# A change to a kernel

A Trainium2 kernel in raw Bass. Each change is traced through the code before it is run; then its result is given, and at the end why.

## The inputs

The reference program's inputs, by name, type and shape:

~~~text
L0_attn_hidden_states: float32 [1, 1024, 256]
L0_attn_ln1_w: float32 [256]
L0_attn_W_in: float32 [256, 770]
L0_attn_conv_w: float32 [4, 512]
L0_attn_conv_b: float32 [512]
L0_attn_dt_bias: float32 [2]
L0_attn_A_log: float32 [2]
L0_attn_D: float32 [2]
L0_attn_norm_w: float32 [256]
L0_attn_W_out: float32 [256, 256]
L0_attn_ln2_w: float32 [256]
L0_attn_w1: float32 [256, 1024]
L0_attn_w3: float32 [256, 1024]
L0_attn_w2: float32 [1024, 256]
L0_ffn_factors: float32 [8, 256, 256]
L0_ffn_bias: float32 [256]
L1_attn_W_Q: float32 [32, 256, 64]
L1_attn_W_K: float32 [8, 256, 64]
L1_attn_W_V: float32 [8, 256, 64]
L1_attn_W_O: float32 [8, 64, 256]
L1_ffn_gate_w: float32 [8, 256]
L1_ffn_w1: float32 [8, 704, 256]
L1_ffn_w3: float32 [8, 704, 256]
L1_ffn_w2: float32 [8, 256, 704]
~~~

## The kernel

This version passes the check below. Parts that the changes do not touch are left out, as marked.

~~~python
from contextlib import ExitStack
import numpy as np
import concourse.bass as bass
from concourse import mybir
F32 = mybir.dt.float32
F32R = mybir.dt.float32r
BF16 = mybir.dt.bfloat16
I32 = mybir.dt.int32
U32 = mybir.dt.uint32
ALU = mybir.AluOpType
ACT = mybir.ActivationFunctionType
AX_X = mybir.AxisListType.X
P = 128
T = 1024
TT = T // P
D = 256
KD = D // P
GT = 4
GROUPS = TT // GT
GW = GT * P
EPS = 1e-5
H_SSD = 2
N_IN = 770
CONV_BLOCKS = 4
TAPS = 4
FF = 1024
FB = FF // P
RANK = 8
HEADS = 8
DH = 64
QH = 32 // HEADS
QKV = HEADS * DH
QB = QKV // P
E = 8
I = 704
IH = I // 2
IB = (I + P - 1) // P
ILAST = I - (IB - 1) * P
TOP = 2
TILES_MAX = TOP * T // P + E - 1
SLOT_TILES = E * TT + 1
SLOT_W = D + 4
MASK = -1.0e30
C_LN1, C_NORM, C_LN2, C_CONVW, C_CONVB, C_DTB, C_ALOG, C_D = 0, 2, 4, 6, 22, 26, 28, 30
N_SMALL = 32
C_IDENT, C_LE, C_GT, C_LT, C_ONES, C_NEGS, C_NEGA, C_IOTA = 0, 128, 256, 384, 512, 640, 768, 896
C_TOKEN = C_IOTA + 24
N_CONST = C_TOKEN + TT + 1
def build(nc, x_in, small_in, const_in, w_in, w_out, f_w13, f_w2, factors, ffn_bias, wq, wk, wv, wo,
          gate, m_w1, m_w3, m_w2, m_w2t, out):
    slots_in = nc.dram_tensor("expert_in", [SLOT_TILES * P, SLOT_W], F32, kind="Internal").ap()
    with ExitStack() as ctx:
        def sb(name, cols, dt=F32):
            return ctx.enter_context(nc.sbuf_tensor(name, [P, cols], dt))
        def sem(name):
            return ctx.enter_context(nc.semaphore(name))
        def view(tensor, start, *dims):
            n = int(np.prod(dims))
            a = tensor[:, start:start + n]
            if len(dims) == 2:
                return a.rearrange("p (a b) -> p a b", a=dims[0])
            if len(dims) == 3:
                return a.rearrange("p (a b c) -> p a b c", a=dims[0], b=dims[1])
            return a
        def overlay(name, below, cols):
            with nc.sbuf_tensor(name + "_below", [P, below], F32):
                with nc.sbuf_tensor(name, [P, cols], F32R) as t:
                    return t
        K_AT = 2 * E * KD * I - HEADS * T
# ... lines 70 to 72 left out
        mid = sb("mid", E * IB * D)
# ... lines 74 to 89 left out
        ew3 = view(early, E * KD * I, E, KD * I)
# ... lines 91 to 97 left out
        decays = view(mid, at, 2, 4 * P); at += 8 * P
        mt = view(mid, at, 2, H_SSD * P); at += 4 * P
        ce = view(mid, at, 2, H_SSD * P); at += 4 * P
        sq = view(mid, at, 2, H_SSD * P); at += 4 * P
        state = view(mid, at, 2, H_SSD, P); at += 2 * H_SSD * P
        assert at <= E * IB * D
        qT = view(mid, 0, QB, T)
        v_sb = view(mid, 2 * QB * T, TT, QKV)
        ew2 = view(mid, 0, E, IB * D)
        work = sb("work", 7 * 1024)
        zT = view(work, 5120, QB, P)
        wo_sb = view(work, 6144, QB, D)
        sgate = [view(work, 0, GW), view(work, GW, GW)]
        at = 0
        xs = view(work, at, 2, SLOT_W); at += 2 * SLOT_W
        eg = view(work, at, 2, IH); at += I
        ea = view(work, at, 2, I); at += 2 * I
        eaT = view(work, at, 2, IB, P); at += 2 * IB * P
        ey = view(work, at, 2, D); at += 2 * D
        assert at <= 7 * 1024
# ... lines 118 to 152 left out
        slot_i_t = sb("slot_i", TOP * TT, U32); slot_i = view(slot_i_t, 0, TT, TOP)
        ecmp = view(bias_sb, 0, 24, E)
        eid_f = bias_sb[:, 216:240]
        eid = sb("eid", 24, I32)
        region = sb("region", 24, I32)
        dest = top_i_t[:, 0:24]
        w_first, w_second = bias_sb[:, 0:24], bias_sb[:, 24:48]
        dest_now = slot_i_t[:, 0:2]
        w_now = rs_t[:, 0:2]
        q_split = view(overlay("q_split", 2 * TT * D + KD * T - HEADS * P, HEADS * P), 0, HEADS, P)
        with nc.sbuf_tensor("rows", [P, 2 * TT * D + KD * T + TT * SLOT_W], F32) as rows_t:
            x = view(rows_t, 0, TT, D)
            xn_t = rows_t[:, TT * D:2 * TT * D]
            xn = view(xn_t, 0, TT, D)
            hT_t = rows_t[:, 2 * TT * D:2 * TT * D + KD * T]
            hT = view(hT_t, 0, KD, T)
            slot_rows = view(rows_t, 2 * TT * D + KD * T, TT, SLOT_W); hh = slot_rows[:, :, 0:D]
        routed_T = view(work, 5632, 2, KD * P)
        probs = [work[:, b * 1024:(b + 1) * 1024] for b in range(3)] + [hT_t[:, 0:1024]]
        pT = [work[:, 3072:4096], work[:, 4096:5120], xn_t[:, 0:1024], xn_t[:, 1024:2048]]
        split_t = sb("split", 4 * KD * I, F32R)
        split_w = [[view(split_t, (w * 2 + part) * KD * I, KD, I) for part in range(2)] for w in range(2)]
        xsT_t = sb("xsT", 4 * D, F32R)
        xsT = [[view(xsT_t, (2 * part + b) * D, KD, P) for b in range(2)] for part in range(2)]
        ps = ctx.enter_context(nc.psum_tensor("ps", [P, 8, 512], F32))
        s_x = [sem(f"x_loaded{g}") for g in range(GROUPS)]
        s_ident = sem("identity_loaded")
# ... lines 180 to 183 left out
        s_e13, s_e2 = sem("expert_w13_loaded"), sem("expert_w2_loaded")
# ... lines 185 to 187 left out
        s_var, s_rstd, s_hh, s_tr, s_hT = (sem(n) for n in (
            "variance", "rstd", "normalised", "transposed", "feature_major"))
# ... lines 190 to 198 left out
        s_yv, s_yr = sem("y_variance"), sem("y_rstd")
        s_wn = sem("wout_scaled")
        s_mo, s_r2 = sem("mixer_out"), sem("mixer_residual")
        s_xr = sem("x_plus_residual")
        s_gu, s_sg, s_fa, s_fo, s_x1 = (sem(n) for n in (
            "ffn_gate_up", "ffn_silu", "ffn_act", "ffn_out", "x1"))
        s_fsum, s_wqsum = sem("factors_summed"), sem("wq_summed")
        s_xb, s_mx, s_x2 = sem("x_plus_bias"), sem("mixing"), sem("x2")
        s_qkv, s_qa, s_qd = sem("qkv"), sem("qkv_scalar"), sem("qkv_vector")
        s_kdup, s_qhi, s_qs = sem("k_hi_on_both_halves"), sem("q_hi"), sem("q_split")
        s_sc, s_max, s_pr, s_pt, s_pT, s_pv = (sem(n) for n in (
            "scores", "row_max", "exponentials", "probs_transposed", "pT", "attended"))
        s_pinv, s_pn = sem("sum_reciprocal"), sem("probs_normalised")
        s_zT, s_ao, s_x3 = sem("zT"), sem("attn_out"), sem("x3")
        s_rT, s_rTc, s_lg, s_lmax, s_lexp, s_chosen, s_cnt = (sem(n) for n in (
            "routed_transposed", "routed_T", "logits", "logit_max", "logit_exp", "chosen", "counts"))
        s_slots, s_scat, s_table, s_dest = sem("slots"), sem("scattered"), sem("tile_table"), sem("destinations")
        s_now, s_idle = sem("slot_tails_ready"), sem("pool_waited")
        s_xs = [sem(f"slot_tile_loaded{b}") for b in range(2)]
# ... lines 218 to 227 left out
        FILLS = GROUPS * 12
        def is_k(q):
            return 4 <= q % 12 < 8
        def scalar_fills(q):
            return sum(is_k(i) or i % 2 == 0 for i in range(q + 1))
        def vector_fills(q):
            return sum(is_k(i) or i % 2 == 1 for i in range(q + 1))
        def qv_dst(q):
            g, j = divmod(q, 12)
            if j < 4:
                return qT[:, j, g * GW:(g + 1) * GW], float(DH) ** -0.5
            return v_sb[:, g * GT + j - 8, :], 1.0
        def k_parts(q):
            g, j = divmod(q, 12)
            c = slice(g * GW, (g + 1) * GW)
            for h in range(2):
                half, other = slice(h * DH, (h + 1) * DH), slice((1 - h) * DH, (2 - h) * DH)
                n = 2 * (j - 4) + h
                yield half, k_hi[half, n, c], k_hi[other, n, c], k_lo[half, j - 4, c]
        block = ctx.enter_context(nc.Block())
        PH_MIX, PH_FFN, PH_FAC, PH_ATT, PH_MOE = range(5)
        IN_FILLS = [(g, fb) for g in range(GROUPS) for fb in range(2, 6)] + [(g, fb) for g in range(GROUPS)
                                                                            for fb in range(2)]
        LAST = TILES_MAX - 1
        @block.sync
        def _(sp):
# ... lines 254 to 273 left out
            sp.dma_start(wo_sb, wo.rearrange("(c p) n -> p c n", p=P)).then_inc(s_wo, 16)
            sp.wait_ge(s_qa, scalar_fills(FILLS - 1))
            sp.wait_ge(s_qd, vector_fills(FILLS - 1))
            early_w3 = (K_AT - E * KD * I) // (KD * I)
            for e in range(E):
                sp.dma_start(ew1[:, e], m_w1[:, e]).then_inc(s_e13, 16)
            for e in range(early_w3):
                sp.dma_start(ew3[:, e], m_w3[:, e]).then_inc(s_e13, 16)
            sp.dma_start(out[T:, :], pad[:, 0:D]).then_inc(s_out, 16)
            for t in range(TT - 1):
                sp.wait_ge(s_x3, t + 1)
                sp.dma_start(out[t * P:(t + 1) * P, :], x[:, t, :]).then_inc(s_out, 16)
            sp.wait_ge(s_sc, TT * HEADS)
            for e in range(early_w3, E):
                sp.dma_start(ew3[:, e], m_w3[:, e]).then_inc(s_e13, 16)
            below_v = 2 * QB * T // (IB * D)
            for e in range(below_v):
                sp.dma_start(ew2[:, e, 0:(IB - 1) * D], m_w2[:, e]).then_inc(s_e2, 16)
            sp.wait_ge(s_x3, TT)
            sp.dma_start(out[(TT - 1) * P:T, :], x[:, TT - 1, :]).then_inc(s_out, 16)
            def load_slots(i, b):
                tile = nc.sync.value_load(region[0:1, bass.ds(i, 1)], min_val=0, max_val=SLOT_TILES - 1)
                sp.dma_start(xs[:, b], slots_in[bass.ts(tile, P), :]).then_inc(s_xs[b], 16)
            sp.wait_ge(s_table, 1)
            sp.wait_ge(s_scat, TOP * TT * 16)
            for b in range(2):
                load_slots(b, b)
            for e in range(below_v, E):
                sp.dma_start(ew2[:, e, 0:(IB - 1) * D], m_w2[:, e]).then_inc(s_e2, 16)
            sp.dma_start(mid[0:ILAST, :].rearrange("p (e r) -> p e r", e=E)[:, :, (IB - 1) * D:],
                         m_w2t).then_inc(s_e2, 16)
            with sp.Fori(0, LAST // 2 - 1) as j:
                for b in range(2):
                    sp.wait_ge(s_ext, 2 * j + b + 1)
                    sp.wait_ge(s_dest, 2 * j + b + 1)
                    load_slots(2 * j + b + 2, b)
            sp.wait_ge(s_ext, LAST - 1)
            sp.wait_ge(s_dest, LAST - 1)
            load_slots(LAST, 0)
            sp.wait_ge(s_eys, 16 * TILES_MAX)
        @block.gpsimd
        def _(pool):
            n_pool = [0]
            def link(ins):
                n_pool[0] += 1
                ins.then_inc(s_pool, 1)
                pool.wait_ge(s_pool, n_pool[0])
            nc.gpsimd.memset(mhalf[:, :], -0.5).then_inc(s_pool0, 1)
            nc.gpsimd.memset(xpad[:, :, 0:TAPS - 1], 0.0).then_inc(s_pool0, 1)
            pool.wait_ge(s_pool0, 2)
            nc.gpsimd.memset(pad[:, 0:D], 0.0)
            nc.gpsimd.memset(pad[:, D + 1:D + 2], -1.0)
            nc.gpsimd.memset(pad[:, D + 2:], 0.0)
            def by_head(a):
                return a.rearrange("p (h l) -> p h l", h=H_SSD)
            def along(a):
                return a.unsqueeze(2).broadcast_to([P, H_SSD, P])
            def rstds(ph, g):
                pool.wait_ge(s_var, GROUPS * ph + g + 1)
                c = slice(g * GT, (g + 1) * GT)
                nc.gpsimd.tensor_tensor(rstd[:, c], veps[:, c], mhalf[:, c], ALU.pow).then_inc(s_rstd, 1)
                if ph == PH_MIX:
                    pool.wait_ge(s_var2, g + 1)
                    nc.gpsimd.tensor_tensor(rstd2[:, c], veps2[:, c], mhalf[:, c],
                                            ALU.pow).then_inc(s_rstd2, 1)
            for g in range(GROUPS):
                rstds(PH_MIX, g)
            pool.wait_ge(s_const, 16)
            nc.gpsimd.tensor_copy(pad[:, D:D + 1], cst[:, C_TOKEN + TT:C_TOKEN + TT + 1]).then_inc(s_pad, 1)
            pool.wait_ge(s_fac, 16)
            for r in range(1, RANK):
# ... lines 345 to 368 left out
            pool.wait_ge(s_yv, 1)
            nc.gpsimd.tensor_tensor(rstd2[:, :], veps2[:, :], mhalf[:, :], ALU.pow).then_inc(s_yr, 1)
            for g in range(GROUPS):
                rstds(PH_FFN, g)
            for t in range(TT):
                pool.wait_ge(s_r2, t + 1)
                nc.gpsimd.tensor_tensor(x[:, t, :], x[:, t, :], xn[:, t, :], ALU.add).then_inc(s_xr, 1)
            pool.wait_ge(s_wq, 16)
            for r in range(1, QH):
# ... lines 378 to 380 left out
            ins.then_inc(s_wqsum, 1)
            pool.wait_ge(s_gate, 32)
            for g in range(GROUPS):
                rstds(PH_FAC, g)
                for t in range(g * GT, (g + 1) * GT):
                    pool.wait_ge(s_hh, TT * PH_FAC + t + 1)
                    nc.gpsimd.tensor_tensor(x[:, t, :], x[:, t, :], bias_sb[:, :], ALU.add).then_inc(s_xb, 1)
            for g in range(GROUPS):
                rstds(PH_ATT, g)
            pool.wait_ge(s_rstd, GROUPS * PH_MOE)
            copies = 0
            for q in range(FILLS):
                if is_k(q):
                    pool.wait_ge(s_qa, scalar_fills(q))
                    for half, hi, hi_other, lo in k_parts(q):
                        nc.gpsimd.tensor_copy(hi_other, hi).then_inc(s_kdup, 1)
                        copies += 1
                        pool.wait_ge(s_kdup, copies)
            def split_queries(m):
                i, pair = divmod(m, HEADS // 2)
                if m >= HEADS // 2:
                    pool.wait_ge(s_sc, 2 * (m - HEADS // 2) + 2)
                for h in range(2):
                    half, other = slice(h * DH, (h + 1) * DH), slice((1 - h) * DH, (2 - h) * DH)
                    nc.gpsimd.tensor_copy(q_split[half, 2 * pair + h, :],
                                          qT[half, pair, i * P:(i + 1) * P]).then_inc(s_qhi, 1)
                pool.wait_ge(s_qhi, 2 * m + 2)
                for h in range(2):
                    half, other = slice(h * DH, (h + 1) * DH), slice((1 - h) * DH, (2 - h) * DH)
                    nc.gpsimd.tensor_tensor(q_split[other, 2 * pair + h, :], qT[half, pair, i * P:(i + 1) * P],
                                            q_split[half, 2 * pair + h, :].bitcast(F32), ALU.subtract).then_inc(s_qs, 1)
                    pool.wait_ge(s_qs, 2 * m + h + 1)
            pool.wait_ge(s_padded, (E + 1) * 16)
            pool.wait_ge(s_qd, vector_fills(FILLS - 1))
            for m in range(HEADS // 2):
                split_queries(m)
            for i in range(TT + 2):
                if i + 1 < TT:
                    for pair in range(2):
                        split_queries((i + 1) * HEADS // 2 + pair)
                if i >= 2:
                    t = i - 2
                    pool.wait_ge(s_slots, t + 1)
# ... lines 424 to 427 left out
                if 1 <= i <= TT:
                    t = i - 1
                    pool.wait_ge(s_var, GROUPS * PH_MOE + t + 1)
                    nc.gpsimd.tensor_tensor(rstd[:, t:t + 1], veps[:, t:t + 1], mhalf[:, t:t + 1],
                                            ALU.pow).then_inc(s_rstd, 1)
                    pool.wait_ge(s_rstd, GROUPS * PH_MOE + t + 1)
                if i + 1 < TT:
                    if i >= 2:
# ... lines 436 to 438 left out
            def return_rows(i, b, first=False):
                pool.wait_ge(s_eyc, i + 1)
                if not first:
                    pool.wait_ge(s_eys, 16 * i)
                    pool.wait_ge(s_idle, i)
                nc.gpsimd.tensor_tensor(rstd2[:, 0:1], mhalf[:, 0:1], mhalf[:, 0:1], ALU.mult).then_inc(s_idle, 1)
                nc.gpsimd.indirect_dma_start(
                    out=out, out_offset=bass.IndirectOffsetOnAxis(ap=dest_now[:, b:b + 1], axis=0),
                    in_=ey[:, b], in_offset=None, compute_op=ALU.add).then_inc(s_eys, 16)
# ... lines 448 to 455 left out
        def _(act):
            n_act = [0]
            def link(ins):
                n_act[0] += 1
                ins.then_inc(s_act, 1)
                act.wait_ge(s_act, n_act[0])
            def feature_major(ph, g, scale_col=None):
                act.wait_ge(s_tr, GROUPS * ph + g + 1)
                for k in range(KD):
                    dst = hT[:, k, g * GW:(g + 1) * GW]
                    if scale_col is None:
                        last = nc.scalar.copy(dst, ps[:, k, :])
                    else:
                        last = nc.scalar.activation(dst, ps[:, k, :], ACT.Copy,
                                                    scale=small[:, scale_col + k:scale_col + k + 1])
                last.then_inc(s_hT, 1)
# ... lines 472 to 492 left out
            def convolved(g):
                for c in range(CONV_BLOCKS):
                    act.wait_ge(s_conv, g * 12 + 8 + c + 1)
                    a = cv[:, c, g * GW:(g + 1) * GW]
                    nc.scalar.activation(a, a, ACT.Silu).then_inc(s_xbc, 1)
# ... lines 498 to 512 left out
            def squares(c):
                act.wait_ge(s_yg, c + 1)
                if c >= 2:
                    act.wait_ge(s_ss, c - 1)
                nc.scalar.activation(sq[:, c % 2].rearrange("p (h l) -> p h l", h=H_SSD),
                                     yg[:, :, c * P:(c + 1) * P], ACT.Square).then_inc(s_sq, 1)
            for c in range(TT):
                b = c % 2
                act.wait_ge(s_front_tr, c + 1)
                if c >= 2:
                    act.wait_ge(s_st, c - 1)
                nc.scalar.copy(tok[:, b], ps[:, 0, 0:2 * P]).then_inc(s_tok, 1)
                act.wait_ge(s_front_seg, c + 1)
                nc.scalar.activation(decays[:, b], ps[:, 2, :], ACT.Exp).then_inc(s_exp, 1)
# ... lines 527 to 537 left out
            for g in range(GROUPS):
                feature_major(PH_FAC, g)
            feature_major(PH_ATT, 0)
            for q in range(FILLS):
                if q == 10:
                    feature_major(PH_ATT, 1)
                if is_k(q):
                    act.wait_ge(s_qkv, q + 1)
                    for half, hi, hi_other, lo in k_parts(q):
                        last = nc.scalar.copy(hi, ps[half, 2 + q % 6, :])
                    last.then_inc(s_qa, 1)
                elif q % 2 == 0:
                    act.wait_ge(s_qkv, q + 1)
                    dst, scale = qv_dst(q)
                    nc.scalar.activation(dst, ps[:, 2 + q % 6, :], ACT.Copy, scale=scale).then_inc(s_qa, 1)
            def attend(u):
                i, n = divmod(u, HEADS)
                w = (i + 1) * P
                act.wait_ge(s_max, u + 1)
                if u >= 4:
                    act.wait_ge(s_pt, u - 3)
                src = ps[:, 2 * (u % 2):2 * (u % 2) + 2, :].rearrange("p a b -> p (a b)")[:, 0:w]
                nc.scalar.activation(probs[u % 4][:, 0:w], src, ACT.Exp, bias=nmax[:, u:u + 1],
                                     accum_out=psums[:, u:u + 1]).then_inc(s_pr, 1)
            def probs_feature_major(u):
                w = (u // HEADS + 1) * P
                act.wait_ge(s_pt, u + 1)
                if u >= 4:
                    act.wait_ge(s_pv, u // 2 - 1)
                nc.scalar.copy(pT[u % 4][:, 0:w],
                               ps[:, 4:6, :].rearrange("p a b -> p (a b)")[:, 0:w]).then_inc(s_pT, 1)
            def z_feature_major(i):
                act.wait_ge(s_pv, (i + 1) * HEADS // 2)
                if i >= 1:
                    act.wait_ge(s_ao, i)
                nc.scalar.copy(zT.rearrange("p a b -> p (a b)"), ps[:, 6 + i % 2, :]).then_inc(s_zT, 1)
            def routed_feature_major(i):
                act.wait_ge(s_rT, i + 1)
                if i >= 2:
                    act.wait_ge(s_lg, i - 1)
                nc.scalar.copy(routed_T[:, i % 2], ps[:, 6 + i % 2, 0:D]).then_inc(s_rTc, 1)
            def logits_exp(i):
                act.wait_ge(s_lmax, i + 1)
                nc.scalar.activation(prob_e[:, i, :], ps[:, 6 + i % 2, D:D + E], ACT.Exp, bias=rs[0][:, i:i + 1],
                                     accum_out=rs[1][:, i:i + 1]).then_inc(s_lexp, 1)
            for u in range((TT + 1) * HEADS + 5):
                if u >= 2 * HEADS and u % HEADS == 0:
                    routed_feature_major(u // HEADS - 2)
                if u >= 2 * HEADS and u % HEADS == 2:
                    logits_exp(u // HEADS - 2)
                if 3 <= u < TT * HEADS + 3:
                    probs_feature_major(u - 3)
                if u < TT * HEADS:
                    attend(u)
                if HEADS <= u < (TT + 1) * HEADS and u % HEADS == 4:
                    z_feature_major(u // HEADS - 1)
            def expert_silu(i):
                act.wait_ge(s_eg, i + 1)
                act.wait_ge(s_ea, i)
                nc.scalar.activation(eg, ps[:, 0:2, 0:IH], ACT.Silu).then_inc(s_esg, 1)
            def expert_aT(i, b):
                act.wait_ge(s_eat, i + 1)
                nc.scalar.copy(eaT[:, b, 0:4, :].rearrange("p a b -> p (a b)"), ps[:, 4, :]).then_inc(s_eaa, 1)
            def expert_y(i, b, first=False):
                act.wait_ge(s_ey, i + 1)
                act.wait_ge(s_now, i + 1)
                if not first:
                    act.wait_ge(s_eys, 16 * (i - 1))
                nc.scalar.activation(ey[:, b], ps[:, 6, 0:D], ACT.Copy, scale=w_now[:, b:b + 1]).then_inc(s_eyc, 1)
            def weights_hi(e, w):
                nc.scalar.copy(split_w[w][0].rearrange("p k n -> p (k n)").unsqueeze(1),
                               (ew1, ew3)[w][:, bass.ds(e, 1), :]).then_inc(s_whi[w], 1)
            def expert_of(i):
                return nc.scalar.value_load(eid[0:1, bass.ds(i, 1)], min_val=0, max_val=E - 1)
            def slot_tile_hi(i, b):
                act.wait_ge(s_ext, i + 1)
                nc.scalar.copy(xsT[0][b], ps[:, 7, 0:D].rearrange("p (k t) -> p k t", k=KD)).then_inc(s_xhi, 1)
            def next_weights(i, first=False):
                if first:
                    act.wait_ge(s_eg, 1)
                    nc.scalar.activation(eg, ps[:, 0:2, 0:IH], ACT.Silu).then_inc(s_esg, 1)
                else:
                    expert_silu(i)
                e = expert_of(i + 1)
                weights_hi(e, 0)
                act.wait_ge(s_eu, i + 1)
                nc.scalar.copy(idle_act[:, 0:1], mhalf[:, 0:1])
                weights_hi(e, 1)
            act.wait_ge(s_table, 1)
            act.wait_ge(s_e13, 2 * E * 16)
            act.wait_ge(s_out, (TT + 1) * 16)
            act.wait_ge(s_lg, TT)
# ... lines 630 to 636 left out
            def body(i, b, first=False):
                slot_tile_hi(i + 2, b)
                expert_aT(i, b)
                next_weights(i + 1)
                expert_y(i, b, first)
# ... lines 642 to 653 left out
        def _(dve):
            n_dve = [0]
            def link(ins):
                n_dve[0] += 1
                ins.then_inc(s_dve, 1)
                dve.wait_ge(s_dve, n_dve[0])
            V = nc.vector
# ... lines 661 to 680 left out
            def normalise(ph, src, g):
                dve.wait_ge(s_rstd, GROUPS * ph + g + 1)
                for t in range(g * GT, (g + 1) * GT):
                    if ph > 0:
                        dve.wait_ge(s_tr, GROUPS * (ph - 1) + g + 1)
                    if ph == PH_FFN:
                        V.tensor_scalar(hh[:, t, :], src[:, t, :], rstd[:, t:t + 1], None,
                                        ALU.mult).then_inc(s_hh, 1)
                    else:
                        V.tensor_scalar(hh[:, t, :], src[:, t, :], mv[:, t, 0:1], rstd[:, t:t + 1],
                                        ALU.subtract, ALU.mult).then_inc(s_hh, 1)
# ... lines 692 to 694 left out
            for g in range(GROUPS):
                c = slice(g * GT, (g + 1) * GT)
                dve.wait_ge(s_rstd, g + 1)
                link(V.tensor_tensor(veps2[:, c], rstd[:, c], rstd[:, c], ALU.mult))
                link(V.tensor_tensor(veps2[:, c], veps2[:, c], mv[:, c, 1], ALU.mult))
# ... lines 700 to 720 left out
            def row(c):
                return small[:, c:c + H_SSD].unsqueeze(1).broadcast_to([P, TT, H_SSD])
# ... lines 723 to 725 left out
            V.scalar_tensor_tensor(dts_t[:, 48:64], dts_t[:, 96:112], -1.0, dts_t[:, 96:112], ALU.mult,
                                   ALU.min).then_inc(s_dtv, 1)
            def convolve(g):
                dve.wait_ge(s_evac, (g + 1) * CONV_BLOCKS)
                for k in range(TAPS - 1):
                    for c in range(CONV_BLOCKS):
                        if k:
                            dve.wait_ge(s_conv, (g * (TAPS - 1) + k - 1) * CONV_BLOCKS + c + 1)
                        a = cv[:, c, g * GW:(g + 1) * GW]
                        V.scalar_tensor_tensor(a, xpad[:, c, k + g * GW:k + (g + 1) * GW],
                                               small[:, C_CONVW + 4 * c + k:C_CONVW + 4 * c + k + 1], a,
                                               ALU.mult, ALU.add).then_inc(s_conv, 1)
# ... lines 738 to 758 left out
            def masked(c):
                b = c % 2
                dve.wait_ge(s_front_g, c + 1)
                dve.wait_ge(s_exp, c + 1)
                if c >= 2:
                    dve.wait_ge(s_y, c - 1)
                for h in range(H_SSD):
                    last = V.scalar_tensor_tensor(
                        mt[:, b, h * P:(h + 1) * P], ps[:, 1, h * P:(h + 1) * P], dts[0][:, c, h:h + 1],
                        decays[:, b, h * P:(h + 1) * P], ALU.mult, ALU.mult)
                last.then_inc(s_mt, 1)
# ... lines 770 to 794 left out
            def mixer_residual(g):
                for t in range(g * GT, (g + 1) * GT):
                    dve.wait_ge(s_mo, t + 1)
                    V.scalar_tensor_tensor(xn[:, t, :], ps[:, 5 + t % 2, 0:D], rstd2[:, t:t + 1], xn[:, t, :],
                                           ALU.mult, ALU.add).then_inc(s_r2, 1)
            def swiglu(g):
                for f in range(FB):
                    q = g * FB + f
                    dve.wait_ge(s_sg, q + 1)
                    V.tensor_tensor(ffn_a[g][:, f, :], sgate[q % 2], ps[:, 4 + q % 2, :],
                                    ALU.mult).then_inc(s_fa, 1)
            def residual(g, ready, base, done):
                for t in range(g * GT, (g + 1) * GT):
                    dve.wait_ge(ready, t + 1)
                    dve.wait_ge(base, t + 1)
                    V.tensor_tensor(x[:, t, :], x[:, t, :], ps[:, 6 + t % 2, 0:D], ALU.add).then_inc(done, 1)
# ... lines 811 to 830 left out
            for q in range(FILLS):
                if is_k(q):
                    dve.wait_ge(s_qa, scalar_fills(q))
                    for half, hi, hi_other, lo in k_parts(q):
                        last = V.tensor_tensor(lo, ps[half, 2 + q % 6, :], hi.bitcast(F32), ALU.subtract)
                    last.then_inc(s_qd, 1)
                elif q % 2:
                    dve.wait_ge(s_qkv, q + 1)
                    dst, scale = qv_dst(q)
                    V.tensor_scalar(dst, ps[:, 2 + q % 6, :], scale, None, ALU.mult).then_inc(s_qd, 1)
            def row_max(u):
                w = (u // HEADS + 1) * P
                dve.wait_ge(s_sc, u + 1)
                src = ps[:, 2 * (u % 2):2 * (u % 2) + 2, :].rearrange("p a b -> p (a b)")[:, 0:w]
                V.tensor_reduce(nmax[:, u:u + 1], src, AX_X, ALU.max, negate=True).then_inc(s_max, 1)
            def normalised(u):
                w = (u // HEADS + 1) * P
                dve.wait_ge(s_pr, u + 1)
                V.reciprocal(pinv[:, u:u + 1], psums[:, u:u + 1]).then_inc(s_pinv, 1)
                dve.wait_ge(s_pinv, u + 1)
                V.tensor_scalar(probs[u % 4][:, 0:w], probs[u % 4][:, 0:w], pinv[:, u:u + 1], None,
                                ALU.mult).then_inc(s_pn, 1)
            def add_attention(i):
                dve.wait_ge(s_ao, i + 1)
                V.tensor_tensor(x[:, i, :], x[:, i, :], ps[:, 6 + i % 2, 0:D], ALU.add).then_inc(s_x3, 1)
            iota_e = iota[:, 0:E].unsqueeze(1).broadcast_to([P, TOP, E])
            def route_variance(t):
                dve.wait_ge(s_x3, t + 1)
                link(V.bn_stats(stats[:, t, :], x[:, t, :]))
                link(V.bn_aggr(mv[:, t, :], stats[:, t, :]))
                V.tensor_scalar(veps[:, t:t + 1], mv[:, t, 1:2], EPS, None, ALU.add).then_inc(s_var, 1)
            def route_normalise(t):
                dve.wait_ge(s_rstd, GROUPS * PH_MOE + t + 1)
                V.tensor_scalar(hh[:, t, :], x[:, t, :], mv[:, t, 0:1], rstd[:, t:t + 1],
                                ALU.subtract, ALU.mult).then_inc(s_hh, 1)
            def route_max(t):
                dve.wait_ge(s_lg, t + 1)
                V.tensor_reduce(rs[0][:, t:t + 1], ps[:, 6 + t % 2, D:D + E], AX_X, ALU.max,
                                negate=True).then_inc(s_lmax, 1)
# ... lines 870 to 885 left out
            def route_slots(t):
                dve.wait_ge(s_cnt, t + 1)
                before = ps[:, 6 + t % 2, D + E:D + 2 * E]
                totals = ps[:, 6 + t % 2, D + 2 * E:D + 3 * E]
                V.tensor_tensor(rank_e[:, t, :], base_e[:, t, :], before, ALU.add)
                link(V.tensor_tensor(base_e[:, t + 1, :], base_e[:, t, :], totals, ALU.add))
                link(V.tensor_tensor(slot_e[:, t], onehot[:, t],
                                     rank_e[:, t, :].unsqueeze(1).broadcast_to([P, TOP, E]), ALU.mult))
                link(V.tensor_reduce(slot_f[:, t, :], slot_e[:, t], AX_X, ALU.add))
                V.tensor_copy(slot_i[:, t, :], slot_f[:, t, :]).then_inc(s_slots, 1)
# ... lines 896 to 926 left out
            V.tensor_scalar(region[:, :], first_tile, float(SLOT_TILES - 1), None, ALU.min)
            V.tensor_scalar(eid[:, :], eid_f, float(E - 1), None, ALU.min).then_inc(s_table, 1)
            def expert_act(i, b):
                dve.wait_ge(s_esg, i + 1)
                dve.wait_ge(s_eu, i + 1)
                V.tensor_tensor(ea[:, b].rearrange("p (a c) -> p a c", a=2), eg, ps[:, 2:4, 0:IH],
                                ALU.mult).then_inc(s_ea, 1)
            def expert_xT(i, b):
                dve.wait_ge(s_xhi, i + 1)
                V.tensor_tensor(xsT[1][b], ps[:, 7, 0:D].rearrange("p (k t) -> p k t", k=KD), xsT[0][b].bitcast(F32),
                                ALU.subtract).then_inc(s_exT, 1)
                now = bass.ds(i, 1)
                V.tensor_copy(dest[:, now], xs[:, b, D:D + 1])
                V.tensor_scalar(w_first[:, now], xs[:, b, D + 1:D + 2], eid_f[:, now], xs[:, b, D + 2:D + 3],
                                ALU.is_equal, ALU.mult)
                V.tensor_scalar(w_second[:, now], xs[:, b, D + 1:D + 2], eid_f[:, now], xs[:, b, D + 3:D + 4],
                                ALU.not_equal, ALU.mult).then_inc(s_dest, 1)
            def weights_lo(i, w, e):
                dve.wait_ge(s_whi[w], i + 1)
                hi, lo = (a.rearrange("p k n -> p (k n)").unsqueeze(1) for a in split_w[w])
                V.tensor_tensor(lo, (ew1, ew3)[w][:, bass.ds(e, 1), :], hi.bitcast(F32),
                                ALU.subtract).then_inc(s_wlo[w], 1)
            def expert_of(i):
                return nc.vector.value_load(eid[0:1, bass.ds(i, 1)], min_val=0, max_val=E - 1)
            def slot_tails(i, b, first=False):
                dve.wait_ge(s_dest, i + 1)
                if not first:
                    dve.wait_ge(s_eys, 16 * (i - 1))
                now = bass.ds(i, 1)
                V.tensor_copy(dest_now[:, b:b + 1], dest[:, now])
                V.tensor_tensor(w_now[:, b:b + 1], w_first[:, now], w_second[:, now], ALU.add).then_inc(s_now, 1)
            def expert_aT(i, b):
                dve.wait_ge(s_eat, i + 1)
                V.tensor_copy(eaT[:, b, 4, :], ps[:, 5, 0:P])
                V.tensor_copy(eaT[0:ILAST, b, 5, :], ps[0:ILAST, 5, P:2 * P]).then_inc(s_ead, 1)
            dve.wait_ge(s_table, 1)
            e = expert_of(0)
# ... lines 964 to 971 left out
            def body(i, b, first=False):
                e = expert_of(i + 2)
                expert_xT(i + 2, b)
                expert_aT(i, b)
                slot_tails(i, b, first)
                expert_act(i + 1, 1 - b)
                for w in range(2):
                    weights_lo(i + 2, w, e)
# ... lines 980 to 991 left out
        def _(pe):
            mm = nc.tensor.matmul
            def transposes(ph, g):
                if ph or g:
                    pe.wait_ge(s_hT, GROUPS * ph + g)
                for t in range(g * GT, (g + 1) * GT):
                    pe.wait_ge(s_hh, TT * ph + t + 1)
                    for k in range(KD):
                        last = nc.tensor.transpose(ps[:, k, (t % GT) * P:(t % GT + 1) * P],
                                                   hh[:, t, k * P:(k + 1) * P], ident)
                last.then_inc(s_tr, 1)
# ... lines 1003 to 1065 left out
            def square_sum(c):
                pe.wait_ge(s_sq, c + 1)
                for h in range(H_SSD):
                    last = mm(ps[:, 7, c:c + 1], sq[:, c % 2, h * P:(h + 1) * P], ones[:, 0:1],
                              start=(h == 0), stop=(h == 1))
                last.then_inc(s_ss, 1)
# ... lines 1072 to 1090 left out
            for g in range(GROUPS):
                pe.wait_ge(s_hT, GROUPS * PH_FFN + g + 1)
                for f in range(FB):
                    q = g * FB + f
# ... lines 1095 to 1111 left out
            for t in range(TT):
                if t == GT:
                    transposes(PH_FAC, 1)
                if t % GT == 0:
                    pe.wait_ge(s_hT, GROUPS * PH_FAC + t // GT + 1)
                pe.wait_ge(*((s_x1, TT - 1 + t) if t < 2 else (s_x2, t - 1)))
                for k in range(KD):
# ... lines 1119 to 1124 left out
            for q in range(GROUPS * 12):
# ... lines 1126 to 1128 left out
                if j == 0:
                    pe.wait_ge(s_hT, GROUPS * PH_ATT + g + 1)
                if q == 4:
                    pe.wait_ge(s_x2, TT)
                if q >= 6:
                    if is_k(q - 6) or q % 2:
                        pe.wait_ge(s_qd, vector_fills(q - 6))
                    else:
                        pe.wait_ge(s_qa, scalar_fills(q - 6))
                for k in range(KD):
                    bank = ps[:, 2 + q % 6, :]
                    if j < 8:
                        w = wq_sum if j < 4 else wk_sb
                        last = mm(bank, w[:, k, (j % 4) * P:(j % 4 + 1) * P], hT[:, k, g * GW:(g + 1) * GW],
                                  start=(k == 0), stop=(k == KD - 1))
                    else:
                        t = g * GT + j - 8
                        last = mm(bank, hT[:, k, t * P:(t + 1) * P], wv_sb[:, k, :],
                                  start=(k == 0), stop=(k == KD - 1))
                last.then_inc(s_qkv, 1)
            pe.wait_ge(s_qa, scalar_fills(FILLS - 1))
            pe.wait_ge(s_qd, vector_fills(FILLS - 1))
            pe.wait_ge(s_kdup, GROUPS * HEADS)
            def scores(u):
                i, n = divmod(u, HEADS)
                half = slice(64 * (n % 2), 64 * (n % 2) + 64)
                if u >= 2:
                    pe.wait_ge(s_pr, u - 1)
                pe.wait_ge(s_qs, 2 * (u // 2) + 2)
                for a in range(i // 4 + 1):
                    w = min((i + 1) * P - a * 512, 512)
                    mm(ps[:, 2 * (u % 2) + a, 0:w], q_split[:, n, :], k_hi[:, n, a * 512:a * 512 + w],
                       start=True, stop=False)
                    mm(ps[:, 2 * (u % 2) + a, 0:w], q_split[half, n, :], k_lo[half, n // 2, a * 512:a * 512 + w],
                       start=False, stop=(a < i // 4))
                c = (i % 4) * P
                mm(ps[:, 2 * (u % 2) + i // 4, c:c + P], ident_b[:, :], neg_a[:, :],
                   start=False, stop=True).then_inc(s_sc, 1)
            def probs_transposed(u):
                i, n = divmod(u, HEADS)
                pe.wait_ge(s_pn, u + 1)
                if u >= 1:
                    pe.wait_ge(s_pT, u)
                for j in range(i + 1):
                    last = nc.tensor.transpose(ps[:, 4 + j // 4, (j % 4) * P:(j % 4 + 1) * P],
                                               probs[u % 4][:, j * P:(j + 1) * P], ident)
                last.then_inc(s_pt, 1)
            def attended(m):
                i, pair = divmod(m, HEADS // 2)
                pe.wait_ge(s_pT, 2 * m + 2)
                if pair == 0 and i >= 2:
                    pe.wait_ge(s_slots, i - 1)
                for j in range(i + 1):
                    for h in range(2):
                        n = 2 * pair + h
                        last = mm(ps[h * DH:(h + 1) * DH, 6 + i % 2, pair * P:(pair + 1) * P],
                                  v_sb[:, j, n * DH:(n + 1) * DH], pT[(2 * m + h) % 4][:, j * P:(j + 1) * P],
                                  start=(j == 0), stop=(j == i))
                last.then_inc(s_pv, 1)
            def attention_out(i):
                pe.wait_ge(s_zT, i + 1)
                for c in range(QB):
                    last = mm(ps[:, 6 + i % 2, 0:D], zT[:, c, :], wo_sb[:, c, :], start=(c == 0), stop=(c == QB - 1))
                last.then_inc(s_ao, 1)
            pe.wait_ge(s_wo, 16)
            def route_transposed(i):
                pe.wait_ge(s_hh, TT * PH_MOE + i + 1)
                for k in range(KD):
                    last = nc.tensor.transpose(ps[:, 6 + i % 2, k * P:(k + 1) * P], hh[:, i, k * P:(k + 1) * P], ident)
                last.then_inc(s_rT, 1)
            def route_logits(i):
                pe.wait_ge(s_rTc, i + 1)
                for k in range(KD):
                    last = mm(ps[:, 6 + i % 2, D:D + E], routed_T[:, i % 2, k * P:(k + 1) * P], gate_sb[:, k, :],
                              start=(k == 0), stop=(k == KD - 1))
                last.then_inc(s_lg, 1)
            def route_counts(i):
                pe.wait_ge(s_chosen, i + 1)
                mm(ps[:, 6 + i % 2, D + E:D + 2 * E], lt_m, chosen[:, i, :], start=True, stop=True)
                mm(ps[:, 6 + i % 2, D + 2 * E:D + 3 * E], ones, chosen[:, i, :], start=True, stop=True).then_inc(s_cnt, 1)
            pe.wait_ge(s_gate, 32)
            for u in range((TT + 1) * HEADS + 4):
                if u < TT * HEADS:
                    scores(u)
                if 3 <= u < TT * HEADS + 3:
                    probs_transposed(u - 3)
                if HEADS <= u < (TT + 1) * HEADS and u % HEADS == 5:
                    attention_out(u // HEADS - 1)
                if HEADS <= u < (TT + 1) * HEADS and u % HEADS == 7:
                    route_transposed(u // HEADS - 1)
                if u >= 2 * HEADS and u % HEADS == 0:
                    route_logits(u // HEADS - 2)
                if u >= 2 * HEADS and u % HEADS == 3:
                    route_counts(u // HEADS - 2)
                if 4 <= u < TT * HEADS + 4 and u % 2:
                    attended((u - 4) // 2)
            def expert_x(i, b):
                pe.wait_ge(s_xs[b], 8 * (i - b) + 16)
                for k in range(KD):
                    last = nc.tensor.transpose(ps[:, 7, k * P:(k + 1) * P], xs[:, b, k * P:(k + 1) * P], ident)
                last.then_inc(s_ext, 1)
            def expert_up(i, b):
                pe.wait_ge(s_exT, i + 1)
                for w, done in enumerate((s_eg, s_eu)):
                    pe.wait_ge(s_wlo[w], i + 1)
                    for a in range(2):
                        for k in range(KD):
                            for px, pw in ((0, 0), (0, 1), (1, 0)):
                                last = mm(ps[:, 2 * w + a, 0:IH], xsT[px][b][:, k, :],
                                          split_w[w][pw][:, k, a * IH:(a + 1) * IH],
                                          start=(k == 0 and px == pw), stop=(k == KD - 1 and px == 1))
                    last.then_inc(done, 1)
            def expert_aT(i, b):
                pe.wait_ge(s_ea, i + 1)
                for c in range(IB):
                    w = min(P, I - c * P)
                    last = nc.tensor.transpose(ps[0:w, 4 + c // 4, (c % 4) * P:(c % 4 + 1) * P],
                                               ea[:, b, c * P:c * P + w], ident)
                last.then_inc(s_eat, 1)
            def expert_down(i, b, first=False):
                e = nc.tensor.value_load(eid[0:1, bass.ds(i, 1)], min_val=0, max_val=E - 1)
                pe.wait_ge(s_eaa, i + 1)
                pe.wait_ge(s_ead, i + 1)
                if not first:
                    pe.wait_ge(s_eyc, i)
                we = ew2[:, bass.ds(e, 1), :].rearrange("p e (c n) -> p (e c) n", c=IB)
                for c in range(IB):
                    w = min(P, I - c * P)
                    last = mm(ps[:, 6, 0:D], eaT[0:w, b, c, :], we[0:w, c, :], start=(c == 0), stop=(c == IB - 1))
                last.then_inc(s_ey, 1)
            pe.wait_ge(s_e13, 2 * E * 16)
            pe.wait_ge(s_table, 1)
            expert_x(0, 0)
            pe.wait_ge(s_exT, 1)
            expert_x(1, 1)
            expert_up(0, 0)
            pe.wait_ge(s_e2, (E + 1) * 16)
            def body(i, b, first=False):
                pe.wait_ge(s_exT, i + 2)
                expert_x(i + 2, b)
                expert_aT(i, b)
                expert_up(i + 1, 1 - b)
                expert_down(i, b, first)
# ... lines 1272 to 1295 left out
def kernel(**inputs):
# ... lines 1297 to 1299 left out
    def cols(v, n):
        return v.reshape(n, P).T
    def chunks(w):
        return w.reshape(w.shape[0] // P, P, w.shape[1]).transpose(1, 0, 2)
# ... lines 1304 to 1310 left out
    def heads(w):
        return w.reshape(HEADS, KD, P, DH).transpose(2, 1, 0, 3).reshape(P, KD, QKV)
    def expert_up(w):
        return w.transpose(2, 0, 1).reshape(KD, P, E, I).transpose(1, 2, 0, 3).reshape(P, E, KD * I)
    w2 = a["L1_ffn_w2"].transpose(0, 2, 1)
    full = (IB - 1) * P
    data = {
        "x_in": a["L0_attn_hidden_states"].reshape(T, D),
        "small_in": small,
        "const_in": constants(),
        "w_in": a["L0_attn_W_in"],
        "w_out": a["L0_attn_W_out"],
# ... lines 1323 to 1338 left out
    for name, v in data.items():
        v = np.ascontiguousarray(v)
        arrays[name] = v
        args.append(nc.dram_tensor(name, v.shape, mybir.dt.from_np(v.dtype), kind="ExternalInput").ap())
    out = nc.dram_tensor("out", (T + P, D), F32, kind="ExternalOutput").ap()
# ... lines 1344 to 1347 left out
~~~

## The check

Each version is built for the chip and then run in the instruction-level simulator with its race detector on. The run must end, and the outputs must be finite and agree with the reference within bounds. A version can fail by a data race, a semaphore race, a deadlock, NaN or inf, wrong values, a read of memory that it has not written, or a refusal by the build. The simulator fills memory that was never written with NaN and refuses most reads of bytes that still belong to an earlier tile. The race detector takes semaphore waits and drains, with what follows from them, as order. Queue order serves between TensorE's matmuls and transposes, except in the row-tile case below; on another engine it does not order a compute instruction's write after an earlier compute instruction's read, whatever the distance. It also counts as data races, when nothing orders them, two engines on one PSUM bank and 32-partition quadrant, reads included; two matmuls from different row tiles of one tiling mode into one bank and quadrant; and two Pool instructions in which different Q7 cores both read or both write the same 16 partitions, the cores being counted from each operand's start partition. A wait on an engine's compute instruction covers its earlier compute instructions. Most reads of SBUF or PSUM bytes last written under another tensor's name are refused, padding included.

## Change 1, to the kernel above

~~~diff
--- before.py
+++ after.py
@@ -104,8 +104,8 @@
         qT = view(mid, 0, QB, T)
         v_sb = view(mid, 2 * QB * T, TT, QKV)
         ew2 = view(mid, 0, E, IB * D)
+        q_split = view(overlay("q_split", 5120, HEADS * P), 0, HEADS, P)
         work = sb("work", 7 * 1024)
-        zT = view(work, 5120, QB, P)
         wo_sb = view(work, 6144, QB, D)
         sgate = [view(work, 0, GW), view(work, GW, GW)]
         at = 0
@@ -159,7 +159,6 @@
         w_first, w_second = bias_sb[:, 0:24], bias_sb[:, 24:48]
         dest_now = slot_i_t[:, 0:2]
         w_now = rs_t[:, 0:2]
-        q_split = view(overlay("q_split", 2 * TT * D + KD * T - HEADS * P, HEADS * P), 0, HEADS, P)
         with nc.sbuf_tensor("rows", [P, 2 * TT * D + KD * T + TT * SLOT_W], F32) as rows_t:
             x = view(rows_t, 0, TT, D)
             xn_t = rows_t[:, TT * D:2 * TT * D]
@@ -167,7 +166,8 @@
             hT_t = rows_t[:, 2 * TT * D:2 * TT * D + KD * T]
             hT = view(hT_t, 0, KD, T)
             slot_rows = view(rows_t, 2 * TT * D + KD * T, TT, SLOT_W); hh = slot_rows[:, :, 0:D]
-        routed_T = view(work, 5632, 2, KD * P)
+        zT = view(hT_t, 1024, QB, P)
+        routed_T = view(hT_t, 1536, 2, KD * P)
         probs = [work[:, b * 1024:(b + 1) * 1024] for b in range(3)] + [hT_t[:, 0:1024]]
         pT = [work[:, 3072:4096], work[:, 4096:5120], xn_t[:, 0:1024], xn_t[:, 1024:2048]]
         split_t = sb("split", 4 * KD * I, F32R)
@@ -205,7 +205,7 @@
         s_fsum, s_wqsum = sem("factors_summed"), sem("wq_summed")
         s_xb, s_mx, s_x2 = sem("x_plus_bias"), sem("mixing"), sem("x2")
         s_qkv, s_qa, s_qd = sem("qkv"), sem("qkv_scalar"), sem("qkv_vector")
-        s_kdup, s_qhi, s_qs = sem("k_hi_on_both_halves"), sem("q_hi"), sem("q_split")
+        s_qhi, s_qs = sem("q_hi"), sem("q_split")
         s_sc, s_max, s_pr, s_pt, s_pT, s_pv = (sem(n) for n in (
             "scores", "row_max", "exponentials", "probs_transposed", "pT", "attended"))
         s_pinv, s_pn = sem("sum_reciprocal"), sem("probs_normalised")
@@ -283,12 +283,19 @@
             for t in range(TT - 1):
                 sp.wait_ge(s_x3, t + 1)
                 sp.dma_start(out[t * P:(t + 1) * P, :], x[:, t, :]).then_inc(s_out, 16)
+            for e in range(early_w3, E):
+                heads_over = -(-(E * KD * I + (e + 1) * KD * I - K_AT) // T)
+                sp.wait_ge(s_sc, (TT - 1) * HEADS + min(heads_over, HEADS))
+                sp.dma_start(ew3[:, e], m_w3[:, e]).then_inc(s_e13, 16)
             sp.wait_ge(s_sc, TT * HEADS)
-            for e in range(early_w3, E):
-                sp.dma_start(ew3[:, e], m_w3[:, e]).then_inc(s_e13, 16)
             below_v = 2 * QB * T // (IB * D)
             for e in range(below_v):
                 sp.dma_start(ew2[:, e, 0:(IB - 1) * D], m_w2[:, e]).then_inc(s_e2, 16)
+            sp.wait_ge(s_pv, TT * HEADS // 2)
+            for e in range(below_v, E):
+                sp.dma_start(ew2[:, e, 0:(IB - 1) * D], m_w2[:, e]).then_inc(s_e2, 16)
+            sp.dma_start(mid[0:ILAST, :].rearrange("p (e r) -> p e r", e=E)[:, :, (IB - 1) * D:],
+                         m_w2t).then_inc(s_e2, 16)
             sp.wait_ge(s_x3, TT)
             sp.dma_start(out[(TT - 1) * P:T, :], x[:, TT - 1, :]).then_inc(s_out, 16)
             def load_slots(i, b):
@@ -298,10 +305,6 @@
             sp.wait_ge(s_scat, TOP * TT * 16)
             for b in range(2):
                 load_slots(b, b)
-            for e in range(below_v, E):
-                sp.dma_start(ew2[:, e, 0:(IB - 1) * D], m_w2[:, e]).then_inc(s_e2, 16)
-            sp.dma_start(mid[0:ILAST, :].rearrange("p (e r) -> p e r", e=E)[:, :, (IB - 1) * D:],
-                         m_w2t).then_inc(s_e2, 16)
             with sp.Fori(0, LAST // 2 - 1) as j:
                 for b in range(2):
                     sp.wait_ge(s_ext, 2 * j + b + 1)
@@ -387,15 +390,6 @@
                     nc.gpsimd.tensor_tensor(x[:, t, :], x[:, t, :], bias_sb[:, :], ALU.add).then_inc(s_xb, 1)
             for g in range(GROUPS):
                 rstds(PH_ATT, g)
-            pool.wait_ge(s_rstd, GROUPS * PH_MOE)
-            copies = 0
-            for q in range(FILLS):
-                if is_k(q):
-                    pool.wait_ge(s_qa, scalar_fills(q))
-                    for half, hi, hi_other, lo in k_parts(q):
-                        nc.gpsimd.tensor_copy(hi_other, hi).then_inc(s_kdup, 1)
-                        copies += 1
-                        pool.wait_ge(s_kdup, copies)
             def split_queries(m):
                 i, pair = divmod(m, HEADS // 2)
                 if m >= HEADS // 2:
@@ -411,7 +405,9 @@
                                             q_split[half, 2 * pair + h, :].bitcast(F32), ALU.subtract).then_inc(s_qs, 1)
                     pool.wait_ge(s_qs, 2 * m + h + 1)
             pool.wait_ge(s_padded, (E + 1) * 16)
-            pool.wait_ge(s_qd, vector_fills(FILLS - 1))
+            pool.wait_ge(s_rstd, GROUPS * PH_MOE)
+            pool.wait_ge(s_qa, scalar_fills(QB - 1))
+            pool.wait_ge(s_qd, vector_fills(QB - 1))
             for m in range(HEADS // 2):
                 split_queries(m)
             for i in range(TT + 2):
@@ -544,7 +540,8 @@
                 if is_k(q):
                     act.wait_ge(s_qkv, q + 1)
                     for half, hi, hi_other, lo in k_parts(q):
-                        last = nc.scalar.copy(hi, ps[half, 2 + q % 6, :])
+                        nc.scalar.copy(hi, ps[half, 2 + q % 6, :])
+                        last = nc.scalar.copy(hi_other, ps[half, 2 + q % 6, :])
                     last.then_inc(s_qa, 1)
                 elif q % 2 == 0:
                     act.wait_ge(s_qkv, q + 1)
@@ -585,12 +582,12 @@
                     routed_feature_major(u // HEADS - 2)
                 if u >= 2 * HEADS and u % HEADS == 2:
                     logits_exp(u // HEADS - 2)
+                if HEADS <= u < (TT + 1) * HEADS and u % HEADS == 4:
+                    z_feature_major(u // HEADS - 1)
                 if 3 <= u < TT * HEADS + 3:
                     probs_feature_major(u - 3)
                 if u < TT * HEADS:
                     attend(u)
-                if HEADS <= u < (TT + 1) * HEADS and u % HEADS == 4:
-                    z_feature_major(u // HEADS - 1)
             def expert_silu(i):
                 act.wait_ge(s_eg, i + 1)
                 act.wait_ge(s_ea, i)
@@ -1148,7 +1145,6 @@
                 last.then_inc(s_qkv, 1)
             pe.wait_ge(s_qa, scalar_fills(FILLS - 1))
             pe.wait_ge(s_qd, vector_fills(FILLS - 1))
-            pe.wait_ge(s_kdup, GROUPS * HEADS)
             def scores(u):
                 i, n = divmod(u, HEADS)
                 half = slice(64 * (n % 2), 64 * (n % 2) + 64)
@@ -1207,7 +1203,7 @@
                 mm(ps[:, 6 + i % 2, D + E:D + 2 * E], lt_m, chosen[:, i, :], start=True, stop=True)
                 mm(ps[:, 6 + i % 2, D + 2 * E:D + 3 * E], ones, chosen[:, i, :], start=True, stop=True).then_inc(s_cnt, 1)
             pe.wait_ge(s_gate, 32)
-            for u in range((TT + 1) * HEADS + 4):
+            for u in range((TT + 1) * HEADS + 5):
                 if u < TT * HEADS:
                     scores(u)
                 if 3 <= u < TT * HEADS + 3:
@@ -1218,7 +1214,7 @@
                     route_transposed(u // HEADS - 1)
                 if u >= 2 * HEADS and u % HEADS == 0:
                     route_logits(u // HEADS - 2)
-                if u >= 2 * HEADS and u % HEADS == 3:
+                if u >= 2 * HEADS and u % HEADS == 4:
                     route_counts(u // HEADS - 2)
                 if 4 <= u < TT * HEADS + 4 and u % 2:
                     attended((u - 4) // 2)
~~~

### Trace

1. The hunks, in order.
 - `q_split` becomes an overlay with 5120 columns below it, opened just before `work`; the old `zT` at `work` 5120 goes.
 - The old `q_split` overlay before `rows` goes.
 - `zT` moves to `hT_t` 1024 and `routed_T` to `hT_t` 1536.
 - `s_kdup` goes.
 - SP: late `ew3` loads wait per expert on `s_sc`; the last `ew2` loads and `m_w2t` move up behind `s_pv`.
 - Pool: the K copies go, and the wait on all of `s_qd` becomes waits for fills 0 to 3.
 - ACT: each K half is copied twice from PSUM; `z_feature_major` moves ahead of `probs_feature_major` and `attend`.
 - PE: the `s_kdup` wait goes, the loop gains a trip, and `route_counts` moves from remainder 3 to 4.

2. Place of `q_split`. HEADS*P = 1024, so it spans `work` columns 5120 to 6143, provided both start at one base. `overlay` opens and closes its tensors immediately before `work = sb(...)`, with nothing between, so the base is shared. `probs` uses 0 to 3071, `pT` 3072 to 5119, and `wo_sb` starts at 6144. The MoE views add up to 520+704+1408+1536+512 = 4680. Could a `work` name overwrite a byte read as `q_split`? No printed view does.

3. Place of `zT` and `routed_T`. `hT_t` has 2048 columns and `probs[3]` takes 0 to 1023. `zT` is 1024 to 1535, `routed_T` 1536 to 2047: no overlap. Is `hT` still being read? `zT` is first written after `act.wait_ge(s_pv, 4)`. PE issues `attended` after all QKV matmuls, and the Trainium skill's TensorE page states that matmuls complete in program order. Writes and reads both go under the name `rows`. The `s_ao` and `s_lg` waits still guard reuse.

4. Pool's early start. `split_queries(0..3)` reads `qT[half, pair, 0:128]`, filled by q = 0..3. scalar_fills(3) = 2 (q 0, 2) and vector_fills(3) = 2 (q 1, 3), so all four are covered. Do later trips read group 1 too early? m = 4 waits `s_sc >= 2`; PE issues scores only after `s_qa` and `s_qd` for all 24 fills. Covered.

5. The dropped wait on all of `s_qd` had kept the old `q_split` off `hT`; the new one does not touch `hT`. Could an earlier reader of `work` 5120 to 6143 still run? GROUPS = 2, and `rstds(PH_ATT, 1)` waits `s_var >= 8`, behind the mixing phase that produced x2, so FFN and mixing readers are done. QKV weights remain as possible readers, and their views are among the lines left out. The printed evidence is that SP loads `ew1` into `early` only after every fill, while `wo_sb` carries no such wait in the printed part. No printed weight view lies in these columns. The retained `s_rstd` wait of 8 also keeps Pool's last rstd write ahead of the next Pool work.

6. ACT's K copies. `hi_other` takes partitions 64 to 127 from PSUM partitions 0 to 63, or the reverse; starts are 0 and 64, and both operands have 64 partitions. ScalarE may read PSUM and write SBUF; the Trainium skill does not say that input and output must share a start. The output is the same F32R tensor with the same rounding as `hi`. n differs between h = 0 and h = 1, so the four destinations of a fill are distinct. `last` is now the fourth copy, so `s_qa` covers both halves. DVE reads the bank only after `s_qa`, so the two engines do not meet there.

7. Without `s_kdup`, does PE still see both halves? `pe.wait_ge(s_qa, scalar_fills(FILLS - 1))` covers every ACT copy. Bank reuse at q >= 6 waits `s_qd` for a K fill, which itself follows `s_qa`. The earlier owners of these columns are past at q = 4 through `pe.wait_ge(s_x2, TT)`.

8. `ew3` early loads. K_AT = 22528 - 8192 = 14336, and `early_w3` = 3072 // 1408 = 2. For e = 2 the end is 15488, 1152 columns into K: heads_over 2, wait 58. For e = 5 the end is 19712, 5376 over: 6 heads, wait 62. For e = 7 the end is 22528, 8192 over: 8, wait 64. Scores u = 56 + n is the last reader of head n, one `s_sc` increment per u. This rests on head n standing at K_AT + 1024n, which the definition of K_AT supports. The count is exact, and the bytes are later read under `early`, as written. `s_e13` still totals 16 loads.

9. `ew2`. `below_v` = 8192 // 1536 = 5; e = 5 starts at 7680 and e = 7 ends at 12288. These columns hold `v_sb` from 8192 and, below it, attention data finished by `s_sc` 64. `attended` runs m = 0..31, so `s_pv >= 32` means every `v_sb` read is done. The `m_w2t` load touches only the tail chunk of each expert, which no `ew2` load writes. `s_e2` totals 5+3+1 = 9 loads, equal to E + 1. SP's new wait depends on nothing that SP has yet to issue: the weights and `wo_sb` are already queued.

10. ACT order, deadlock? `z_feature_major(i)` runs at U = 8i+12 and needs `attended(4i+3)`, issued by PE at 8i+11. That step needs scores(8i+11), hence attend(8i+9), and probs_transposed(8i+8), hence `s_pT` 8i+8. ACT delivered `probs_feature_major(8i+7)` at U = 8i+10. For i = 0, U is 12 and the PE step 11; for i = 7, 68 and 67. PE needs nothing from ACT's step U, so no cycle forms.

11. `route_counts(t)` now runs at PE step 8t+20. The next claimant of bank 6+t%2 is `attended(4(t+2))` at step 8t+21, which waits `s_slots` t+1. The counts are issued one step before, so that wait can be met. The last one is t = 7 at u = 76, and `range(77)` includes it; its other branches are idle.

12. Who waits on the later counts? Pool trip i waits `s_slots` i-1, fed by step 8i+4. Scores(8i+4) needs the split of m = 4i+2, made in trip i-1, so Pool is not awaiting itself. On DVE, `route_slots` must come after `normalised(8t+17)` and `row_max(8t+18)`. DVE's loop order is partly left out (route_choice), so its exact place is not shown. The one-step shift leaves room up to `row_max(8t+22)`, which PE cannot feed before the slots are made.

13. Weighing: every new wait has a matching total, and each relocated buffer has an ordered last reader. The riskiest new access is the early `ew3` DMA over `k_hi`, closed by `sp.wait_ge(s_sc, (TT - 1) * HEADS + min(heads_over, HEADS))`. What stays open is unseen: other views of `work` and DVE's loop order. The forecast is a pass.

Verdict before the run: it passes the check (chance of passing: 82 in 100).

### Result

The version passed the check.

## Why change 1 passed

A near version read memory that it had not written, or went out of bounds:

~~~text
RuntimeError: Attempt to read data for sbuf tensor rows (id: 42) accessed memory that's potentially conflicting with
  - q_split (line 67, 
~~~

From that version to this one:

~~~diff
--- before.py
+++ after.py
@@ -105,6 +105,6 @@
         v_sb = view(mid, 2 * QB * T, TT, QKV)
         ew2 = view(mid, 0, E, IB * D)
+        q_split = view(overlay("q_split", 5120, HEADS * P), 0, HEADS, P)
         work = sb("work", 7 * 1024)
-        zT = view(work, 5120, QB, P)
         wo_sb = view(work, 6144, QB, D)
         sgate = [view(work, 0, GW), view(work, GW, GW)]
@@ -160,5 +160,4 @@
         dest_now = slot_i_t[:, 0:2]
         w_now = rs_t[:, 0:2]
-        q_split = view(overlay("q_split", 2 * TT * D + KD * T - HEADS * P, HEADS * P), 0, HEADS, P)
         with nc.sbuf_tensor("rows", [P, 2 * TT * D + KD * T + TT * SLOT_W], F32) as rows_t:
             x = view(rows_t, 0, TT, D)
@@ -168,5 +167,6 @@
             hT = view(hT_t, 0, KD, T)
             slot_rows = view(rows_t, 2 * TT * D + KD * T, TT, SLOT_W); hh = slot_rows[:, :, 0:D]
-        routed_T = view(work, 5632, 2, KD * P)
+        zT = view(hT_t, 1024, QB, P)
+        routed_T = view(hT_t, 1536, 2, KD * P)
         probs = [work[:, b * 1024:(b + 1) * 1024] for b in range(3)] + [hT_t[:, 0:1024]]
         pT = [work[:, 3072:4096], work[:, 4096:5120], xn_t[:, 0:1024], xn_t[:, 1024:2048]]
~~~

The riskiest part is Pool's earlier start. It now splits the first queries after `pool.wait_ge(s_qa, scalar_fills(QB - 1))` and `pool.wait_ge(s_qd, vector_fills(QB - 1))`, that is after fills 0 to 3 of 24, while PE still has QKV matmuls that read `hT`. What keeps this right is the new place, `view(overlay("q_split", 5120, HEADS * P), 0, HEADS, P)`, taken just before `work`: columns 5120 to 6143 of `work`, clear of `hT`.

The near version still had `q_split` over `rows`, at 2*TT*D + KD*T - HEADS*P = 5120. `hT_t` begins at column 4096 of `rows`, so those bytes are `hT_t` 1024 to 2047, the whole k = 1 half of `hT`. Its message says that a read of `rows` met bytes of `q_split`; the reader is likely a QKV matmul on `hT[:, k, ...]`, though the message names no instruction. The deciding rule comes from the check: most reads of SBUF or PSUM bytes last written under another tensor's name are refused. In the kernel before the change, `pool.wait_ge(s_qd, vector_fills(FILLS - 1))` had held Pool back until every QKV matmul was done, since the last fill, q = 23, is one of DVE's.

`zT` and `routed_T` may take the freed half of `hT_t`, since they are written only after attention has begun.

On a chip. No chip run of this version is shown, and a pass in the simulator leaves that open.

The trace in hindsight. The forecast was right. Step 5 decided it: the dropped wait on all of `s_qd` "had kept the old `q_split` off `hT`; the new one does not touch `hT`". Steps 2 and 3 supply the columns. The near run confirms the hazard that step 5 describes. The pass settles, for the simulator, step 5's open doubt about earlier readers of `work` 5120 to 6143, step 8's inferred place of the K heads, and step 12's unseen DVE loop order; all three rested partly on left-out lines. Step 12's remark that the split of m = 4i+2 is made in trip i-1 also leans on partly left-out Pool lines.

To carry over. When a wait on all fills is narrowed to the first few so that a writer starts early, check which bytes its overlaid buffer shares with operands that the remaining fills still read, and whether the buffer moved along with the wait.
